# A change to a kernel

A Trainium2 kernel in raw Bass. Each change is traced through the code before it is run; then its result is given, and at the end why.

## The inputs

The reference program's inputs, by name, type and shape:

~~~text
x: float32 [16, 128, 512]
ctx_512: float32 [16, 128, 128]
L0_xattn_q_norm_w: float32 [512]
L0_xattn_k_norm_w: float32 [128]
L0_xattn_w_out: float32 [512, 512]
L0_ffn_w_up_q: int32 [2048, 512]
L0_ffn_w_up_scale: float32 [2048, 8]
L0_ffn_b_up: float32 [2048]
L0_ffn_w_up_lora_a: float32 [512, 16]
L0_ffn_w_up_lora_b: float32 [16, 2048]
L0_ffn_w_down_q: int32 [512, 2048]
L0_ffn_w_down_scale: float32 [512, 32]
L0_ffn_b_down: float32 [512]
L0_ffn_w_down_lora_a: float32 [2048, 16]
L0_ffn_w_down_lora_b: float32 [16, 512]
~~~

## The kernel

This version passes the check below. Parts that the changes do not touch are left out, as marked.

~~~python
from contextlib import ExitStack
import concourse.bass as bass
import numpy as np
from concourse import mybir
F32 = mybir.dt.float32
F32R = mybir.dt.float32r
F16 = mybir.dt.float16
I32 = mybir.dt.int32
ALU = mybir.AluOpType
ACT = mybir.ActivationFunctionType
AXX = mybir.AxisListType.X
P = 128
EPS = 1e-5
SCALE_STEPS = 17
XN_SCALE = 1024.0
Q_TOP, K_TOP = 2.0 ** 10, 2.0 ** 11
# ... lines 17 to 39 stand in the diff
    B, T, C = x.shape
    CK = ctx.shape[2]
    HD, NG = 32, 4
    NN = C // HD // NG
    H = wuq.shape[0]
    R = wua.shape[1]
    KC, HC = C // P, H // P
    HG = 4
# ... lines 48 to 59 stand in the diff
        def sem(name):
            return es.enter_context(nc.semaphore(name))
        wu_hi, wu_lo = sb("wu_hi", [P, KC, H], F16), sb("wu_lo", [P, KC, H], F16)
        wd_hi, wd_lo = sb("wd_hi", [P, HC, C], F16), sb("wd_lo", [P, HC, C], F16)
        wo_hi, wo_lo = sb("wo_hi", [P, NN, C], F32R), sb("wo_lo", [P, NN, C], F32R)
# ... lines 65 to 69 left out
        x2_hi = x2[:, 0:1024].bitcast(F16).rearrange("p (h t) -> p h t", h=HC)
        x2_lo = x2[:, 1024:2048].bitcast(F16).rearrange("p (h t) -> p h t", h=HC)
# ... lines 72 to 81 left out
        qw_bc, kw_bc = high_area[:, 2368:2368 + C], high_area[:, 2880:2880 + CK]
        R3 = 3 * R
# ... lines 84 to 91 left out
        cw, sw = sb("cw", [P, C]), sb("sw", [P, C])
        cwk, swk = sb("cwk", [P, CK]), sb("swk", [P, CK])
        tabs = sb("tabs", [P, 2 * P + 2 * HD])
        ident, mask = tabs[:, 0:P], tabs[:, P:2 * P]
        cos_s, sin_s = tabs[:, 2 * P:2 * P + HD], tabs[:, 2 * P + HD:]
# ... lines 97 to 106 left out
        ident16, minus16 = sb("ident16", [P, P], F16), sb("minus16", [P, P], F16)
# ... lines 108 to 114 left out
        arg, inv = sb("arg", [P, 2, 2]), sb("inv", [P, 2, 2])
        arg2, inv2 = sb("arg2", [P, 2]), sb("inv2", [P, 2])
        minus_half = sb("minus_half", [P, 2])
        nmax = sb("nmax", [P, 2, NN * NG])
        rsum, rinv = sb("rsum", [P, 2, NN * NG]), sb("rinv", [P, 2, NN * NG])
        s_up, s_dn = sb("s_up", [P, HC, C // QB]), sb("s_dn", [P, KC, H // QB])
        b_up = sb("b_up", [P, HC])
# ... lines 122 to 124 left out
        kap = sb("kap", [P, 8])
        su, sd = sb("su", [P, 1]), sb("sd", [P, 1])
        wmax, wpow2, wsq = sb("wmax", [P, 2]), sb("wpow2", [P, 2]), sb("wsq", [P, 2])
        arg_mul, arg_add, score_scale = sb("arg_mul", [P, 2]), sb("arg_add", [P, 2]), sb("score_scale", [P, 1])
        def bank(name):
            return es.enter_context(nc.psum_tensor(name, [P, 512], F32))
# ... lines 131 to 137 stand in the diff
        wq_in = [sem(f"wq_in{i}") for i in range(4)]
        down_bias_in, b_flat_in = sem("down_bias_in"), sem("b_flat_in")
        x_in = [sem(f"x_in{i}") for i in range(RING)]
# ... lines 141 to 145 left out
        scale_steps, scales_ready = sem("scale_steps"), sem("scales_ready")
        tables_ready, pool_consts = sem("tables_ready"), sem("pool_consts")
        norm_scale_steps = sem("norm_scale_steps")
        bias_scaled = sem("bias_scaled")
        a_high, a_low, b_high, b_low = sem("a_high"), sem("a_low"), sem("b_high"), sem("b_low")
        ident_cast, minus_cast, b_turned = sem("ident_cast"), sem("minus_cast"), sem("b_turned")
# ... lines 152 to 155 left out
        w_turned, w_high, w_rest, w_low = sem("w_turned"), sem("w_high"), sem("w_rest"), sem("w_low")
        x_stats, x_moments, ctx_sq = sem("x_stats"), sem("x_moments"), sem("ctx_sq")
        norm_args, norms = sem("norm_args"), sem("norms")
# ... lines 159 to 168 left out
        xn2_ready, xn2_turned, xn_high, xn_low = sem("xn2_ready"), sem("xn2_turned"), sem("xn_high"), sem("xn_low")
        up_done, x2_high, x2_low = sem("up_done"), sem("x2_high"), sem("x2_low")
        ff_read, down_done, down_read, y_base = sem("ff_read"), sem("down_done"), sem("down_read"), sem("y_base")
# ... lines 172 to 174 left out
            v = v.rearrange("p (h s d) -> p h s d", s=2, d=HD // 2)
            return v[:, :, ::-1, :] if swap else v
        def scale_of(t):
# ... lines 178 to 213 stand in the diff
            def load_batch(n):
                c = n % RING
                if n >= RING:
                    sp.wait_ge(x1_ready, n - RING + 1)
                sp.dma_start(xt[:, c, :], x[n]).then_inc(x_in[c], 16)
                if n >= RING:
                    sp.wait_ge(heads_out, n - RING + 1)
                sp.dma_start(kvt[:, c, :], ctx[n]).then_inc(kv_in[c], 16)
            def load_group(g):
                if g >= 4:
                    sp.wait_ge(w_turned, 4 * (g - 3))
                src = wuq_v[g] if g < 4 else wdq_v[g - 4]
                sp.dma_start(stage_i[:, g % 4], src).then_inc(wq_in[g % 4], 16)
            def store(n):
# ... lines 228 to 245 stand in the diff
            load_batch(3)
            sp.dma_start(bd_bc[:], bd.rearrange("(a n) -> a n", a=1).broadcast_to([P, C])).then_inc(down_bias_in, 16)
            sp.wait_ge(parts_empty, 2)
            for s in range(SLOTS):
                n = at(s, R_KLOW)
                if n is not None:
                    sp.wait_ge(k_low, n + 1)
                    sp.wait_ge(k_high, n + 1)
                    if n > 0:
                        sp.wait_ge(scores, 4 * n)
                    sp.dma_start_transpose(kT[:], k3[:].rearrange("p g a d -> p (g a d)")).then_inc(k_turned, 16)
                n = at(s, R_QLOW)
                if n is not None:
                    sp.wait_ge(q_low, n + 1)
                    sp.wait_ge(q_high, n + 1)
                    if n > 0:
                        sp.wait_ge(scores, 4 * n)
# ... lines 263 to 275 left out
        def _(pool):
# ... lines 277 to 280 left out
            pool.memset(minus_half[:], -0.5).then_inc(pool_consts, 1)
            pool.memset(ones8[:], 1.0).then_inc(pool_consts, 1)
            def rotary_tables(*tables):
                for dst, w, tab, swap in tables:
                    n = w.shape[1] // HD
                    pool.tensor_tensor(halves(dst[:], False), halves(w, swap),
                                       tab.rearrange("p (s d) -> p s d", s=2).unsqueeze(1).broadcast_to([P, n, 2, HD // 2]),
                                       ALU.mult).then_inc(tables_ready, 1)
            def dequant(t):
                g, j = divmod(t, 4)
                v, vi = stage[:, g % 4, j, :], stage_i[:, g % 4, j, :]
                pool.wait_ge(wq_in[g % 4], 16 * (g // 4 + 1))
                pool.tensor_scalar(v, vi, -7.5, 1.0, ALU.add, ALU.mult).then_inc(deq_g1, 1)
                pool.wait_ge(deq_g1, t + 1 - len([u for u in DVE_TILES if u < t]))
# ... lines 295 to 300 stand in the diff
                kv = kvt[:, c, :]
                if n > 0:
                    pool.wait_ge(k_low, n)
                pool.tensor_tensor(k_cos[:], kv, cwk[:], ALU.mult).then_inc(k_parts, 1)
                pool.tensor_tensor(halves(k_sin[:], False), halves(kv, True), halves(swk[:], False),
# ... lines 306 to 316 stand in the diff
                    if n is not None:
                        p = n % 2
                        pool.wait_ge(inv_sums, 4 * n + m + 1)
                        pool.tensor_tensor(pr[:, m], pr[:, m],
                                           rinv[:, p, 4 * m:4 * m + 4].unsqueeze(2).broadcast_to([P, NG, P]),
                                           ALU.mult).then_inc(probs, 1)
            def cosines(s):
                n = at(s, R_COSINES)
                if n is not None:
                    pool.wait_ge(x_centred, n + 1)
                    if n > 0:
                        pool.wait_ge(q_ready, n)
                    pool.tensor_tensor(t_cos[:], xc[:], cw[:], ALU.mult).then_inc(q_cos, 1)
            def norm_and_residual(s):
                n = at(s, R_POW2)
                if n is not None:
                    p = n % 2
                    pool.wait_ge(arg2_ready, n + 1)
                    pool.tensor_tensor(inv2[:, p:p + 1], arg2[:, p:p + 1], minus_half[:, 0:1],
                                       ALU.pow).then_inc(norm2, 1)
                n = at(s, R_NORM2)
                if n is not None:
# ... lines 339 to 341 left out
                    pool.wait_ge(x1_ready, n + 1)
                    if n >= 2:
                        pool.wait_ge(y_out[p], 16 * (n // 2))
# ... lines 345 to 368 stand in the diff
                          wda.rearrange("(c p) r -> p c r", p=P)).then_inc(scales_in, 16)
            act.dma_start(b_nat[:], bu.rearrange("(c p) -> c p", p=P)).then_inc(scales_in, 16)
            def order_wout():
                act.wait_ge(wout_in, 16)
                for j in range(KC):
                    act.activation(wo_nat[:, j, :].rearrange("p (n g d) -> p n g d", g=NG, d=HD),
                                   wo_raw[:, j, :].rearrange("p (g n d) -> p n g d", g=NG, d=HD),
                                   ACT.Copy).then_inc(wo_ordered, 1)
# ... lines 377 to 392 stand in the diff
                    act.wait_ge(a_turned, i + 1)
                    act.activation(dst, ff[i % 2][0:R3, :].bitcast(F16)[:, 0:n], ACT.Copy).then_inc(a_copied, 1)
# ... lines 395 to 405 stand in the diff
                    act.wait_ge(q_ready, n + 1)
                    if n > 0:
                        act.wait_ge(q_turned, 16 * n)
                    act.activation(q3[:, :, 0:3:2, :], q[:].rearrange("p (h d) -> p h d", d=HD).unsqueeze(2)
                                   .broadcast_to([P, NN * NG, 2, HD]), ACT.Copy).then_inc(q_high, 1)
            def split_heads_out(s):
                n = at(s, R_OSPLIT)
                if n is not None:
                    act.wait_ge(heads_out, n + 1)
                    act.activation(oT_hi[:].rearrange("p n t -> p (n t)"), tb[1][:], ACT.Copy).then_inc(o_high, 1)
            def exponentials(s):
                for m in range(NN):
                    n = at(s, R_EXP[m])
                    if n is not None:
                        p = n % 2
                        act.wait_ge(row_max, 4 * n + m + 1)
                        for g in range(NG):
                            j = 4 * m + g
                            last = act.activation(pr[:, m, g, :], pr[:, m, g, :], ACT.Exp,
# ... lines 425 to 436 stand in the diff
                    if n > 0:
# ... lines 438 to 449 stand in the diff
                    act.activation(xnT_hi[:, n % 2], kxb[:].rearrange("p (k t) -> p k t", k=KC),
                                   ACT.Copy, scale=XN_SCALE).then_inc(xn_high, 1)
            def hidden_high(s):
# ... lines 453 to 485 stand in the diff
                return pe.matmul(dst, src, ident[0:src.shape[0], 0:src.shape[0]], is_transpose=True, **kw)
            def spread_tops():
                pe.wait_ge(tops_ready, 7)
                turn(sbk[1][0:8, 0:P], tops[:], start=True, stop=True).then_inc(tops_turned, 1)
                pe.wait_ge(pool_consts, 2)
                pe.wait_ge(diag8_ready, 1)
                pe.matmul(tb[0][:, 0:8], ones8[:], diag8[:], start=True, stop=True).then_inc(tops_spread, 1)
            def wout_turn(m):
# ... lines 494 to 498 left out
                for j in range(KC):
                    last = turn(tb[m % 2][:, P * j:P * j + P], wo_nat[:, j, P * m:P * m + P], start=True, stop=True)
                last.then_inc(wo_turned, 1)
            def lora_turn():
# ... lines 503 to 505 left out
                for i, chunks in enumerate((range(0, 4), range(4, 12), range(12, 20))):
                    if i == 2:
                        pe.wait_ge(a_copied, 1)
                    for j, b in enumerate(chunks):
                        last = pe.transpose(ff[i % 2][0:R3, 64 * j:64 * j + 64].bitcast(F16),
                                            a_parts[:, b].rearrange("p k r -> p (k r)"), ident16[:])
                    last.then_inc(a_turned, 1)
# ... lines 513 to 525 stand in the diff
                    a, b = a_dn3[:, P * (t - UP_TILES):P * (t - UP_TILES) + P], b_dn3[:]
                pe.matmul(bank[:], a, b, start=True, stop=False, skip_group_check=True)
                if j == 0:
                    by_dve = len([u for u in DVE_TILES if u < 4 * g + 4])
                    pe.wait_ge(deq_v, by_dve)
                    pe.wait_ge(deq_g, 4 * g + 4 - by_dve)
                for i in range(4):
                    last = turn(bank[:, P * i:P * i + P], stage[:, g % 4, i, P * j:P * j + P],
                                start=False, stop=(i == 3), skip_group_check=True)
                last.then_inc(w_turned, 1)
            def weights_rest(t):
                if t == 0:
# ... lines 538 to 544 stand in the diff
                    if n is not None:
                        pe.wait_ge(probs, 4 * n + m + 1)
                        if m >= 2:
                            pe.wait_ge(probsT, 4 * n + m - 1)
                        elif n == 0:
                            pe.wait_ge(wo_low, NN - 1 + m)
# ... lines 551 to 554 left out
                        for g in range(NG):
                            last = turn(tb[m % 2][:, P * g:P * g + P], pr[:, m, g, :], start=True, stop=True)
                        last.then_inc(probs_turned, 1)
# ... lines 558 to 565 stand in the diff
            def products(s):
                for m in range(NN):
                    n = at(s, R_SCORES[m])
                    if n is not None:
                        if m == 0:
                            pe.wait_ge(q_turned, 16 * n + 16)
                            pe.wait_ge(k_turned, 16 * n + 16)
                            if n == 0:
                                pe.wait_ge(bias_scaled, 1)
                        if 4 * n + m >= 2:
                            pe.wait_ge(masked, 4 * n + m - 1)
                        for g in range(NG):
                            last = pe.matmul(sbk[m % 2][:, P * g:P * g + P], qT[0:HD3, 4 * m + g, :], kT[0:HD3, g, :],
                                             start=True, stop=True)
                        last.then_inc(scores, 1)
                n = at(s, R_PV)
                if n is not None:
                    pe.wait_ge(probsT, 4 * n + 4)
                    for g in range(NG):
                        d = slice(HD * g, HD * g + HD)
                        last = pe.matmul(tb[1][d, :], kvt[:, n % RING, d], prT[:, g].rearrange("p n t -> p (n t)"),
                                         start=True, stop=True)
                    last.then_inc(heads_out, 1)
                n = at(s, R_PROJ)
                if n is not None:
                    pe.wait_ge(o_low, n + 1)
                    if n == 0:
                        pe.wait_ge(wo_low, NN)
                    terms = ((oT_hi, wo_hi), (oT_lo, wo_hi), (oT_hi, wo_lo))
                    for i, (a, b) in enumerate(terms):
                        for m in range(NN):
                            last = pe.matmul(tb[0][:], a[:, m, :], b[:, m, :],
                                             start=(i == 0 and m == 0), stop=(i == 2 and m == NN - 1))
                    last.then_inc(projected, 1)
            def feed_forward(s):
                for g in range(4):
                    n = at(s, R_UP, g)
                    if n is not None:
                        if g == 0:
# ... lines 605 to 611 stand in the diff
                            cols = slice(P * (HG * g + h), P * (HG * g + h) + P)
                            for m in range(KC):
                                for i, (a, b) in enumerate(terms):
                                    last = pe.matmul(bank[:, P * h:P * h + P], a[:, m, cols], b[:, p, m, :],
                                                     start=(h == 0 and m == 0 and i == 0), stop=(m == KC - 1 and i == 2),
                                                     skip_group_check=True)
                        last.then_inc(up_done, 1)
                for part in range(4):
                    n = at(s, R_DOWN, part)
                    if n is not None:
                        if part == 0:
                            pe.wait_ge(*down_free[n])
                        pe.wait_ge(x2_low, 4 * n + part + 1)
                        if n == 0:
                            pe.wait_ge(w_low, UP_TILES + 4 * part + 4)
                        terms = ((x2_hi, wd_hi), (x2_lo, wd_hi), (x2_hi, wd_lo))
                        for h in range(HG * part, HG * part + HG):
                            for i, (a, b) in enumerate(terms):
                                last = pe.matmul(ff[down_bank[n]][:], a[:, h, :], b[:, h, :],
                                                 start=(h == 0 and i == 0), stop=(h == HC - 1 and i == 2))
# ... lines 632 to 656 stand in the diff
            def link(ins, wait=True):
                step[0] += 1
                ins.then_inc(scale_steps, 1)
                if wait:
                    dve.wait_ge(scale_steps, step[0])
            def norm_scales():
                done = [0]
                def link(ins, wait=True):
                    done[0] += 1
                    ins.then_inc(norm_scale_steps, 1)
                    if wait:
                        dve.wait_ge(norm_scale_steps, done[0])
                dve.wait_ge(norm_w_in, 16 * 2)
                for j, w in enumerate((qw_bc, kw_bc)):
# ... lines 671 to 678 left out
            def find_tops():
                dve.memset(tops[:], 0.0).then_inc(tops_zero, 1)
                dve.wait_ge(tops_zero, 1)
                dve.wait_ge(scales_in, 16 * 5)
                dve.wait_ge(b_flat_in, 16 * 2)
                for j, v in enumerate((s_up[:].rearrange("p a b -> p (a b)"), s_dn[:].rearrange("p a b -> p (a b)"),
                                       a_nat[:, 0:KC * R], a_nat[:, KC * R:], b_up_flat, b_dn_flat, b_nat[:])):
                    dve.tensor_reduce(tops[0:v.shape[0], j:j + 1], v, AXX, ALU.max,
                                      apply_absolute_value=True).then_inc(tops_ready, 1)
            def spread_tops():
                dve.wait_ge(tops_turned, 1)
                dve.tensor_reduce(top8[:], sbk[1][0:8, 0:P], AXX, ALU.max).then_inc(top8_ready, 1)
                dve.wait_ge(top8_ready, 1)
                dve.tensor_scalar(diag8[:], ident[0:8, 0:8], top8[:], None, ALU.mult).then_inc(diag8_ready, 1)
                dve.wait_ge(tops_spread, 1)
                dve.tensor_scalar(tops_all[:], tb[0][:, 0:8], 1.0, None, ALU.mult).then_inc(tops_taken, 1)
# ... lines 695 to 717 left out
            def lora_a_low():
                dve.wait_ge(a_high, 2)
                for cols, chunks, kx in ((slice(0, KC * R), slice(0, KC), 2), (slice(KC * R, None), slice(KC, None), 3)):
                    dve.scalar_tensor_tensor(a_parts[:, chunks, 1, :], a_nat[:, cols].rearrange("p (c r) -> p c r", r=R),
                                             kap[:, kx:kx + 1], a_parts[:, chunks, 0, :],
                                             ALU.mult, ALU.subtract).then_inc(a_low, 1)
            def lora_b_low(pieces):
                rows = slice(2 * R, R3)
                for i, (dst, src, kx) in tuple(enumerate(b_pieces))[pieces]:
                    dve.wait_ge(b_high, i + 1)
                    dve.scalar_tensor_tensor(dst[rows], src[rows], kap[rows, kx:kx + 1], dst[rows],
                                             ALU.mult, ALU.subtract).then_inc(b_low, 1)
# ... lines 730 to 756 left out
            def hidden(s):
                for g in range(4):
                    n = at(s, R_UP, g + 1)
                    if n is not None:
                        dve.wait_ge(up_done, 4 * n + g + 1)
                        if 4 * n + g >= 2:
                            dve.wait_ge(x2_high, 4 * n + g - 1)
                        dve.scalar_tensor_tensor(z[:, g % 2], ff[up_bank[n, g]][:].rearrange("p (h t) -> p h t", h=HG), su[:],
                                                 b_up[:, HG * g:HG * g + HG].unsqueeze(2).broadcast_to([P, HG, P]),
                                                 ALU.mult, ALU.add).then_inc(ff_read, 1)
# ... lines 767 to 774 left out
            def input_stats(s):
                n = at(s, R_STATS)
                if n is not None:
                    dve.wait_ge(x_in[n % RING], 16 * (n // RING + 1))
                    dve.bn_stats(stats[:, n % 2, :], xt[:, n % RING, :]).then_inc(x_stats, 1)
            def input_moments(s):
                n = at(s, R_STATS)
                if n is not None:
                    p = n % 2
                    dve.wait_ge(ctx_sq, n + 1)
                    dve.wait_ge(x_stats, n + 1)
                    dve.tensor_scalar(arg[:, p, 1:2], ssq[:, p:p + 1], arg_mul[:, 1:2], arg_add[:, 1:2],
                                      ALU.mult, ALU.add).then_inc(norm_args, 1)
                    dve.bn_aggr(mv[:, p, :], stats[:, p, :]).then_inc(x_moments, 1)
                    dve.wait_ge(x_moments, n + 1)
                    dve.tensor_scalar(arg[:, p, 0:1], mv[:, p, 1:2], arg_mul[:, 0:1], arg_add[:, 0:1],
                                      ALU.mult, ALU.add).then_inc(norm_args, 1)
            def centre(s):
                n = at(s, R_CENTRE)
                if n is not None:
                    p = n % 2
                    dve.wait_ge(norms, n + 1)
                    if n > 0:
# ... lines 798 to 803 stand in the diff
                    if n == 0:
                        dve.wait_ge(tables_ready, 4)
                    dve.tensor_tensor(halves(t_sin[:], False), halves(xc[:], True), halves(sw[:], False),
                                      ALU.mult).then_inc(q_sin, 1)
            def residual(s):
                n = at(s, R_X1)
# ... lines 810 to 822 left out
            def mask_and_max(s):
                for m in range(NN):
                    n = at(s, R_MASK[m])
                    if n is not None:
                        p = n % 2
                        dve.wait_ge(scores, 4 * n + m + 1)
                        dve.scalar_tensor_tensor(pr[:, m], sbk[m % 2][:].rearrange("p (g t) -> p g t", g=NG), score_scale[:],
                                                 mask.unsqueeze(1).broadcast_to([P, NG, P]),
                                                 ALU.mult, ALU.add).then_inc(masked, 1)
                        dve.wait_ge(masked, 4 * n + m + 1)
                        dve.tensor_reduce(nmax[:, p, 4 * m:4 * m + 4], pr[:, m], AXX, ALU.min).then_inc(row_max, 1)
            def queries(s):
                n = at(s, R_QLOW)
                if n is not None:
                    dve.wait_ge(q_high, n + 1)
                    dve.tensor_tensor(q3[:, :, 1, :], q[:].rearrange("p (h d) -> p h d", d=HD), q3[:, :, 0, :],
                                      ALU.subtract).then_inc(q_low, 1)
            def attention_late(s):
# ... lines 841 to 852 left out
                if n is not None:
# ... lines 854 to 857 left out
                    dve.tensor_scalar(xn2[:], x1[:, p, :], mv2[:, p, 0:1], inv2[:, p:p + 1],
                                      ALU.subtract, ALU.mult).then_inc(xn2_ready, 1)
                n = at(s, R_TURN2)
                if n is not None:
                    dve.wait_ge(xn_high, n + 1)
                    dve.scalar_tensor_tensor(xnT_lo[:, n % 2], kxb[:].rearrange("p (k t) -> p k t", k=KC),
                                             XN_SCALE, xnT_hi[:, n % 2], ALU.mult, ALU.subtract).then_inc(xn_low, 1)
            def result(s):
                n = at(s, R_RESULT)
                if n is not None:
# ... lines 868 to 870 left out
                    dve.scalar_tensor_tensor(y[:, p, :], ff[down_bank[n]][:], sd[:], y[:, p, :],
                                             ALU.mult, ALU.add).then_inc(down_read, 1)
# ... lines 873 to 908 stand in the diff
def shape_tables(T=128, HD=32, theta=10000.0):
    f = np.float32
# ... lines 911 to 917 left out
def kernel(**inputs):
# ... lines 919 to 923 left out
    for name, a in [(n, inputs[n]) for n in _INS] + list(shape_tables().items()):
# ... lines 925 to 931 left out
~~~

## The check

Each version is built for the chip and then run in the instruction-level simulator with its race detector on. The run must end, and the outputs must be finite and agree with the reference within bounds. A version can fail by a data race, a semaphore race, a deadlock, NaN or inf, wrong values, a read of memory that it has not written, or a refusal by the build. The simulator fills memory that was never written with NaN and refuses most reads of bytes that still belong to an earlier tile.

## Change 1, to the kernel above

~~~diff
--- before.py
+++ after.py
@@ -17,23 +17,23 @@
 W_TOP, A_TOP, X2_TOP = 2.0 ** 13, 2.0 ** 10, 2.0 ** 14
 BIG = 1e30
 PERIOD = 8
-R_STATS, R_CENTRE, R_SINES, R_COSINES, R_ROPE = (0, 1), (1, 2), (1, 3), (1, 4), (2, 6)
-R_KSPLIT, R_KLOW = (1, 3), (1, 4)
-R_QSPLIT, R_QLOW = (2, 7), (2, 8)
-R_SCORES = ((4, 11), (5, 12), (6, 13), (7, 14))
-R_MASK = ((5, 12), (6, 13), (7, 14), (8, 15))
-R_EXP = ((6, 13), (7, 14), (8, 15), (9, 16))
-R_PROBS = ((7, 14), (8, 15), (9, 16), (10, 17))
-R_PT = ((8, 15), (9, 16), (10, 17), (11, 18))
-R_PV, R_OSPLIT, R_PROJ, R_X1, R_POW2, R_NORM2, R_TURN2 = (12, 20), (13, 21), (13, 21), (14, 22), (14, 23), (15, 24), (16, 25)
-R_UP, R_DOWN = (18, 26), (22, 30)
-R_RESULT = (26, 34)
+R_STATS, R_CENTRE, R_SINES, R_COSINES, R_ROPE = (0, 3, 8, 12), (1, 4, 9, 13), (1, 4, 10, 14), (1, 4, 10, 15), (2, 5, 12, 17)
+R_KSPLIT, R_KLOW = (1, 4, 10, 14), (1, 5, 11, 15)
+R_QSPLIT, R_QLOW = (2, 5, 12, 18), (2, 6, 13, 19)
+R_SCORES = ((4, 8, 16, 23), (4, 9, 17, 24), (5, 10, 18, 25), (5, 11, 19, 26))
+R_MASK = R_SCORES
+R_EXP = ((5, 9, 17, 24), (5, 10, 18, 25), (6, 11, 19, 26), (6, 12, 20, 27))
+R_PROBS = ((6, 10, 18, 25), (6, 11, 19, 26), (7, 12, 20, 27), (7, 13, 21, 28))
+R_PT = ((7, 11, 19, 26), (7, 12, 20, 27), (8, 13, 21, 28), (8, 14, 22, 29))
+R_PV, R_OSPLIT, R_PROJ, R_X1 = (9, 16, 24, 32), (9, 16, 24, 32), (10, 17, 25, 33), (10, 17, 25, 33)
+R_POW2, R_NORM2, R_TURN2 = (10, 17, 26, 34), (11, 18, 27, 35), (12, 19, 28, 36)
+R_UP, R_DOWN, R_RESULT = (13, 21, 29, 37), (17, 25, 33, 41), (21, 29, 37, 45)
 UP_TILES, DOWN_TILES = 16, 16
 TILES = UP_TILES + DOWN_TILES
-TILE_AT = tuple(2 + (3 * t) // 4 if t < UP_TILES else 14 + (t - 16) // 2 if t < 26 else t - 7 for t in range(TILES))
-DEQ_LEAD = 4
-DVE_TILES = tuple(range(0, TILES, 2))
-WOUT_AT = 4
+TILE_AT = (3, 3, 4, 4, 5, 5, 6, 6, 7, 8, 8, 9, 10, 10, 11, 11, 12, 12, 13, 13, 14, 14, 15, 15, 16, 16, 17, 17, 18, 18, 19, 19)
+DEQ_AT = (2, 2, 2, 2, 3, 3, 4, 4, 5, 5, 6, 6, 7, 8, 8, 9, 9, 10, 10, 11, 11, 12, 12, 13, 13, 13, 14, 14, 15, 15, 16, 16)
+DVE_TILES = (0, 1, 2, 4, 5, 6, 8, 10, 12, 14, 16, 18, 20, 22, 24, 26, 28, 30)
+WOUT_AT = 3
 RING = 4
 def build(nc, x, ctx, qw, kw, wo, wuq, wus, bu, wua, wub, wdq, wds, bd, wda, wdb,
           tabs_d, out):
@@ -48,12 +48,12 @@
     QB = 64
     SC = float(np.float32(1.0) / np.sqrt(np.float32(HD)))
     assert T == P and CK == P and B == 16 and HC == 16 and KC == 4 and NN == 4
-    SLOTS = PERIOD * (B - 2) + R_RESULT[1] + 1
+    SLOTS = PERIOD * (B - 4) + R_RESULT[3] + 1
     def at(s, r, after=0):
-        if s - after == r[0]:
-            return 0
-        n, rest = divmod(s - after - r[1], PERIOD)
-        return n + 1 if rest == 0 and 0 <= n < B - 1 else None
+        if s - after in r[0:3]:
+            return r.index(s - after)
+        n, rest = divmod(s - after - r[3], PERIOD)
+        return n + 3 if rest == 0 and 0 <= n < B - 3 else None
     with ExitStack() as es:
         def sb(name, shape, dt=F32):
             return es.enter_context(nc.sbuf_tensor(name, shape, dt))
@@ -131,7 +131,7 @@
         ff = [bank("ff0"), bank("ff1")]
         sbk = [bank("sb0"), bank("sb1")]
         tb = [bank("tb0"), bank("tb1")]
-        kxb = bank("kxb")
+        wb, kxb = bank("wb"), bank("kxb")
         norm_w_in = sem("norm_w_in")
         consts_in, scales_in, wout_in = sem("consts_in"), sem("scales_in"), sem("wout_in")
         b_in = sem("b_in")
@@ -178,36 +178,38 @@
             g, j = divmod(t, 4)
             v = s_up[:, t, :] if g < 4 else s_dn[:, j, 8 * (g - 4):8 * (g - 4) + 8]
             return v.unsqueeze(2).broadcast_to([P, 8, QB])
+        def tile_bank(t):
+            return kxb if t % 2 else wb
         def tiles_at(s):
             return [t for t in range(TILES) if TILE_AT[t] == s]
         def tiles_to_dequantise(s):
-            return [t for t in range(TILES) if max(TILE_AT[4 * (t // 4)] - DEQ_LEAD + t % 4, 1) == s]
+            return [t for t in range(TILES) if DEQ_AT[t] == s]
         b_pieces = ((b_up3[:, 0:512], b_up_in[:, 0:512], 4), (b_up3[:, 512:], b_up_in[:, 512:], 4),
                     (b_dn3[:], b_dn_in, 5))
-        tile_bank, up_bank, down_bank, up_taken = {}, {}, {}, {}
-        tile_free, up_free, down_free = {}, {}, {}
-        freed_by = [None, None]
-        taken, last_bank, down_holds = 0, 1, None
+        tile_free, turn_free, up_bank, up_free, down_bank, down_free = {}, {}, {}, {}, {}, {}
+        freed_by, last_bank, last_turn = [None, None], 1, None
         for s in range(SLOTS):
+            n = at(s, R_TURN2)
+            if n is not None:
+                turn_free[n] = last_turn
+                last_turn = (xn_low, n + 1)
             for t in tiles_at(s):
-                last_bank = 1 - down_holds if down_holds is not None else 1 - last_bank
-                tile_bank[t], tile_free[t] = last_bank, freed_by[last_bank]
-                freed_by[last_bank] = (w_low, t + 1)
+                if t % 2:
+                    tile_free[t] = last_turn
+                    last_turn = (w_low, t + 1)
+                else:
+                    tile_free[t] = (w_low, t - 1) if t > 0 else None
             for g in range(4):
                 n = at(s, R_UP, g)
                 if n is not None:
-                    down_holds = None
                     last_bank = 1 - last_bank
                     up_bank[n, g], up_free[n, g] = last_bank, freed_by[last_bank]
-                    taken += 1
-                    up_taken[n, g] = taken
-                    freed_by[last_bank] = (ff_read, taken)
+                    freed_by[last_bank] = (ff_read, 4 * n + g + 1)
             n = at(s, R_DOWN)
             if n is not None:
                 last_bank = 1 - last_bank
                 down_bank[n], down_free[n] = last_bank, freed_by[last_bank]
                 freed_by[last_bank] = (down_read, n + 1)
-                down_holds = last_bank
         block = es.enter_context(nc.Block())
         @block.sync
         def _(sp):
@@ -228,18 +230,17 @@
                 sp.wait_ge(down_read, n + 1)
                 sp.dma_start(out[n], y[:, n % 2, :]).then_inc(y_out[n % 2], 16)
             load_batch(0)
-            sp.dma_start(s_up[:], wus.rearrange("(c p) b -> p c b", p=P)).then_inc(scales_in, 16)
-            sp.dma_start(s_dn[:], wds.rearrange("(c p) b -> p c b", p=P)).then_inc(scales_in, 16)
             for src, dst in ((kw, kw_bc), (qw, qw_bc)):
                 n = src.shape[0]
                 sp.dma_start(dst, src.rearrange("(a n) -> a n", a=1).broadcast_to([P, n])).then_inc(norm_w_in, 16)
+            sp.dma_start(s_dn[:], wds.rearrange("(c p) b -> p c b", p=P)).then_inc(scales_in, 16)
             load_group(0)
             for i in range(3):
                 sp.dma_start(b_up_in[R * i:R * i + R], wub).then_inc(b_in, 16)
                 sp.dma_start(b_dn_in[R * i:R * i + R], wdb).then_inc(b_in, 16)
-            load_batch(1)
             load_group(1)
             sp.dma_start(wo_raw, wo.rearrange("(j p) c -> p j c", p=P)).then_inc(wout_in, 16)
+            load_batch(1)
             load_group(2)
             load_group(3)
             load_batch(2)
@@ -295,6 +296,10 @@
                 pool.wait_ge(scales_ready, 2)
                 pool.tensor_tensor(v.rearrange("p (b c) -> p b c", c=QB), v.rearrange("p (b c) -> p b c", c=QB),
                                    scale_of(t), ALU.mult).then_inc(deq_g, 1)
+            def norm_factors(n):
+                p = n % 2
+                pool.wait_ge(norm_args, 2 * n + 2)
+                pool.tensor_tensor(inv[:, p, :], arg[:, p, :], minus_half[:], ALU.pow).then_inc(norms, 1)
             def keys(n):
                 c, p = n % RING, n % 2
                 pool.wait_ge(kv_in[c], 16 * (n // RING + 1))
@@ -306,11 +311,14 @@
                                    ALU.mult).then_inc(k_parts, 1)
                 pool.wait_ge(k_parts, 2 * n + 2)
                 pool.tensor_tensor(k_sum[:], k_cos[:], k_sin[:], ALU.add).then_inc(k_summed, 1)
-                pool.wait_ge(norm_args, 2 * n + 2)
-                pool.tensor_tensor(inv[:, p, :], arg[:, p, :], minus_half[:], ALU.pow).then_inc(norms, 1)
                 pool.wait_ge(norms, n + 1)
                 pool.wait_ge(k_summed, n + 1)
                 pool.tensor_tensor(k[:], k_sum[:], inv[:, p, 1:2].broadcast_to([P, CK]), ALU.mult).then_inc(k_ready, 1)
+            def lora_b_high():
+                pool.wait_ge(scale_steps, SCALE_STEPS)
+                pool.wait_ge(b_in, 16 * 6)
+                for dst, src, kx in b_pieces:
+                    pool.tensor_scalar(dst, src, kap[0:R3, kx:kx + 1], None, ALU.mult).then_inc(b_high, 1)
             def probabilities(s):
                 for m in range(NN):
                     n = at(s, R_PROBS[m])
@@ -345,24 +353,30 @@
                     pool.tensor_tensor(y[:, p, :], x1[:, p, :], bd_bc[:], ALU.add).then_inc(y_base, 1)
             pool.wait_ge(norm_w_in, 16 * 2)
             pool.wait_ge(consts_in, 16)
-            rotary_tables((cwk, kw_bc, cos_s, False), (swk, kw_bc, sin_s, True))
-            pool.wait_ge(tables_ready, 2)
+            rotary_tables((cwk, kw_bc, cos_s, False), (swk, kw_bc, sin_s, True), (cw, qw_bc, cos_s, False))
+            pool.wait_ge(pool_consts, 1)
+            norm_factors(0)
+            rotary_tables((sw, qw_bc, sin_s, True),)
+            pool.wait_ge(tables_ready, 4)
+            cosines(1)
             keys(0)
-            rotary_tables((cw, qw_bc, cos_s, False), (sw, qw_bc, sin_s, True))
-            pool.wait_ge(tables_ready, 4)
+            lora_b_high()
             for s in range(1, SLOTS):
                 probabilities(s)
-                cosines(s)
+                if s > 1:
+                    cosines(s)
                 for t in tiles_to_dequantise(s):
                     if t not in DVE_TILES:
                         dequant(t)
                 n = at(s, R_STATS)
                 if n is not None:
+                    norm_factors(n)
                     keys(n)
                 norm_and_residual(s)
         @block.scalar
         def _(act):
             act.dma_start(tabs[:], tabs_d).then_inc(consts_in, 16)
+            act.dma_start(s_up[:], wus.rearrange("(c p) b -> p c b", p=P)).then_inc(scales_in, 16)
             act.dma_start(a_nat[:, 0:KC * R].rearrange("p (c r) -> p c r", r=R),
                           wua.rearrange("(c p) r -> p c r", p=P)).then_inc(scales_in, 16)
             act.dma_start(a_nat[:, KC * R:].rearrange("p (c r) -> p c r", r=R),
@@ -377,16 +391,13 @@
             def wout_high(m):
                 act.wait_ge(wo_turned, m + 1)
                 act.activation(wo_hi[:, m, :], tb[m % 2][:], ACT.Copy).then_inc(wo_high, 1)
-            def lora_high():
+            def lora_a_high():
                 act.wait_ge(scale_steps, SCALE_STEPS)
                 for cols, chunks, kx in ((slice(0, KC * R), slice(0, KC), 2), (slice(KC * R, None), slice(KC, None), 3)):
                     src = a_nat[:, cols].rearrange("p (c r) -> p c r", r=R)
                     act.activation(a_parts[:, chunks, 0:3:2, :],
                                    src.unsqueeze(2).broadcast_to([P, src.shape[1], 2, R]),
                                    ACT.Identity, scale=kap[:, kx:kx + 1]).then_inc(a_high, 1)
-                act.wait_ge(b_in, 16 * 6)
-                for dst, src, kx in b_pieces:
-                    act.activation(dst, src, ACT.Identity, scale=kap[0:R3, kx:kx + 1]).then_inc(b_high, 1)
             def lora_copy():
                 for i, dst in enumerate((a_up3[:], a_dn3[:, 0:1024], a_dn3[:, 1024:2048])):
                     n = 1024 if i else 512
@@ -395,11 +406,11 @@
             def weights(t):
                 act.wait_ge(w_turned, t + 1)
                 dst = wu_hi[:, t % 4, 512 * (t // 4):512 * (t // 4) + 512] if t < UP_TILES else wd_hi[:, t - UP_TILES, :]
-                act.activation(dst, ff[tile_bank[t]][:], ACT.Copy).then_inc(w_high, 1)
+                act.activation(dst, tile_bank(t)[:], ACT.Copy).then_inc(w_high, 1)
             def weights_low(t):
                 act.wait_ge(w_rest, t + 1)
                 dst = wu_lo[:, t % 4, 512 * (t // 4):512 * (t // 4) + 512] if t < UP_TILES else wd_lo[:, t - UP_TILES, :]
-                act.activation(dst, ff[tile_bank[t]][:], ACT.Copy).then_inc(w_low, 1)
+                act.activation(dst, tile_bank(t)[:], ACT.Copy).then_inc(w_low, 1)
             def split_queries(s):
                 n = at(s, R_QSPLIT)
                 if n is not None:
@@ -425,12 +436,13 @@
                                                   bias=nmax[:, p, j:j + 1], scale=-1.0,
                                                   accum_out=rsum[:, p, j:j + 1])
                         last.then_inc(exps, 1)
-            def attention(s):
+            def squares(s):
                 n = at(s, R_STATS)
                 if n is not None:
                     act.wait_ge(kv_in[n % RING], 16 * (n // RING + 1))
                     act.activation(sq_junk[:], kvt[:, n % RING, :], ACT.Square,
                                    accum_out=ssq[:, n % 2:n % 2 + 1]).then_inc(ctx_sq, 1)
+            def split_keys(s):
                 n = at(s, R_KSPLIT)
                 if n is not None:
                     act.wait_ge(k_ready, n + 1)
@@ -438,12 +450,14 @@
                         act.wait_ge(k_turned, 16 * n)
                     act.activation(k3[:, :, 0:2, :], k[:].rearrange("p (g d) -> p g d", d=HD).unsqueeze(2)
                                    .broadcast_to([P, NG, 2, HD]), ACT.Copy).then_inc(k_high, 1)
+            def copy_probabilities(s):
                 for m in range(NN):
                     n = at(s, R_PT[m])
                     if n is not None:
                         act.wait_ge(probs_turned, 4 * n + m + 1)
                         act.activation(prT[:, :, m, :], tb[m % 2][:].rearrange("p (g t) -> p g t", g=NG),
                                        ACT.Copy).then_inc(probsT, 1)
+            def turned_second_norm(s):
                 n = at(s, R_TURN2)
                 if n is not None:
                     act.wait_ge(xn2_turned, n + 1)
@@ -453,33 +467,35 @@
                 for g in range(4):
                     n = at(s, R_UP, g + 1)
                     if n is not None:
-                        act.wait_ge(ff_read, up_taken[n, g])
+                        act.wait_ge(ff_read, 4 * n + g + 1)
                         act.activation(x2_hi[:, HG * g:HG * g + HG, :], z[:, g % 2], ACT.Relu).then_inc(x2_high, 1)
             for s in range(SLOTS):
-                if s == 1:
-                    lora_high()
+                hidden_high(s)
+                squares(s)
+                split_heads_out(s)
+                turned_second_norm(s)
+                split_keys(s)
+                split_queries(s)
                 if s == 2:
+                    lora_a_high()
+                if s == 3:
                     lora_copy()
-                hidden_high(s)
-                split_heads_out(s)
-                split_queries(s)
-                ts = tiles_at(s)
-                for i, t in enumerate(ts):
+                copy_probabilities(s)
+                exponentials(s)
+                for t in tiles_at(s):
                     weights(t)
-                    if i > 0:
+                    if t > 0:
                         weights_low(t - 1)
-                attention(s)
-                for t in ts[-1:]:
-                    weights_low(t)
+                if s == TILE_AT[-1] + 1:
+                    weights_low(TILES - 1)
+                if s == WOUT_AT - 1:
+                    order_wout()
+                if WOUT_AT <= s < WOUT_AT + NN:
+                    wout_high(s - WOUT_AT)
                 if s == 0:
                     act.wait_ge(consts_in, 16)
                     act.activation(ident16[:], ident, ACT.Copy).then_inc(ident_cast, 1)
                     act.activation(minus16[:], ident, ACT.Copy, scale=-1.0).then_inc(minus_cast, 1)
-                if s == WOUT_AT - 1:
-                    order_wout()
-                if WOUT_AT <= s < WOUT_AT + NN:
-                    wout_high(s - WOUT_AT)
-                exponentials(s)
         @block.tensor
         def _(pe):
             def turn(dst, src, **kw):
@@ -513,13 +529,13 @@
             def weights(t):
                 if t < 2:
                     pe.wait_ge(a_copied, 3)
-                else:
+                if tile_free[t]:
                     pe.wait_ge(*tile_free[t])
                 g, j = divmod(t, 4)
                 if t in (0, UP_TILES // 4):
                     pe.wait_ge(b_high, 1 if t == 0 else 3)
                     pe.wait_ge(b_low, 1 if t == 0 else 3)
-                bank = ff[tile_bank[t]]
+                bank = tile_bank(t)
                 if t < UP_TILES:
                     a, b = a_up3[:, P * j:P * j + P], b_up3[:, 512 * g:512 * g + 512]
                 else:
@@ -538,7 +554,7 @@
                     pe.wait_ge(minus_cast, 1)
                 pe.wait_ge(w_high, t + 1)
                 hi = wu_hi[:, t % 4, 512 * (t // 4):512 * (t // 4) + 512] if t < UP_TILES else wd_hi[:, t - UP_TILES, :]
-                pe.matmul(ff[tile_bank[t]][:], minus16[:], hi, start=False, stop=True, skip_group_check=True).then_inc(w_rest, 1)
+                pe.matmul(tile_bank(t)[:], minus16[:], hi, start=False, stop=True, skip_group_check=True).then_inc(w_rest, 1)
             def turns(s):
                 for m in range(NN):
                     n = at(s, R_PT[m])
@@ -558,8 +574,8 @@
                 n = at(s, R_TURN2)
                 if n is not None:
                     pe.wait_ge(xn2_ready, n + 1)
-                    if n > 0:
-                        pe.wait_ge(xn_low, n)
+                    if turn_free[n]:
+                        pe.wait_ge(*turn_free[n])
                     for m in range(KC):
                         last = turn(kxb[:, P * m:P * m + P], xn2[:, P * m:P * m + P], start=True, stop=True)
                     last.then_inc(xn2_turned, 1)
@@ -605,7 +621,8 @@
                             pe.wait_ge(xn_low, n + 1)
                         if n == 0:
                             pe.wait_ge(w_low, 4 * g + 4)
-                        pe.wait_ge(*up_free[n, g])
+                        if up_free[n, g]:
+                            pe.wait_ge(*up_free[n, g])
                         bank, p = ff[up_bank[n, g]], n % 2
                         terms = ((wu_hi, xnT_hi), (wu_hi, xnT_lo), (wu_lo, xnT_hi))
                         for h in range(HG):
@@ -632,25 +649,24 @@
                         if part == 3:
                             last.then_inc(down_done, 1)
             for s in range(SLOTS):
+                products(s)
                 turns(s)
                 if s == 0:
                     pe.wait_ge(consts_in, 16)
                     pe.wait_ge(scales_in, 16 * 5)
                     turn(sbk[0][:, 0:HC], b_nat[:], start=True, stop=True).then_inc(b_turned, 1)
                     spread_tops()
-                if s == 1:
+                if s == 2:
                     lora_turn()
-                ts = tiles_at(s)
-                for i, t in enumerate(ts):
+                for t in tiles_at(s):
                     weights(t)
-                    if i > 0:
+                    if t > 0:
                         weights_rest(t - 1)
+                if s == TILE_AT[-1] + 1:
+                    weights_rest(TILES - 1)
                 if WOUT_AT <= s < WOUT_AT + NN:
                     wout_turn(s - WOUT_AT)
                 feed_forward(s)
-                for t in ts[-1:]:
-                    weights_rest(t)
-                products(s)
         @block.vector
         def _(dve):
             step = [0]
@@ -798,6 +814,7 @@
                         dve.wait_ge(q_cos, n)
                     dve.tensor_scalar(xc[:], xt[:, n % RING, :], mv[:, p, 0:1], inv[:, p, 0:1],
                                       ALU.subtract, ALU.mult).then_inc(x_centred, 1)
+            def sines(s):
                 n = at(s, R_SINES)
                 if n is not None:
                     dve.wait_ge(x_centred, n + 1)
@@ -873,36 +890,34 @@
             for s in range(SLOTS):
                 result(s)
                 sums_and_rope(s)
+                hidden(s)
+                input_stats(s)
+                if s == 0:
+                    find_tops()
+                    norm_scales()
+                input_moments(s)
+                if s == 0:
+                    spread_tops()
+                centre(s)
                 if s == 1:
                     find_scales()
+                sines(s)
+                mask_and_max(s)
+                queries(s)
+                attention_late(s)
+                if s == 2:
+                    lora_a_low()
+                    dve.wait_ge(b_turned, 1)
+                    dve.tensor_scalar(b_up[:], sbk[0][:, 0:HC], kap[:, 6:7], None, ALU.mult).then_inc(bias_scaled, 1)
+                residual(s)
                 for t in tiles_to_dequantise(s):
                     if t in DVE_TILES:
                         dequant(t)
-                if s == 1:
-                    lora_a_low()
-                    dve.wait_ge(b_turned, 1)
-                    dve.tensor_scalar(b_up[:], sbk[0][:, 0:HC], kap[:, 6:7], None, ALU.mult).then_inc(bias_scaled, 1)
                 if WOUT_AT < s <= WOUT_AT + NN:
                     wout_low(s - WOUT_AT - 1)
-                hidden(s)
-                if s == 0:
-                    input_stats(s)
-                    norm_scales()
-                    input_moments(s)
-                    find_tops()
-                    spread_tops()
-                else:
-                    input_stats(s)
-                    centre(s)
-                residual(s)
-                mask_and_max(s)
-                queries(s)
                 hidden_low(s)
-                if s > 0:
-                    input_moments(s)
-                attention_late(s)
-                if s in (1, 2):
-                    lora_b_low(slice(0, 1) if s == 1 else slice(1, 3))
+                if s in (2, 3):
+                    lora_b_low(slice(0, 1) if s == 2 else slice(1, 3))
 _INS = ["x", "ctx_512", "L0_xattn_q_norm_w", "L0_xattn_k_norm_w", "L0_xattn_w_out",
         "L0_ffn_w_up_q", "L0_ffn_w_up_scale", "L0_ffn_b_up", "L0_ffn_w_up_lora_a", "L0_ffn_w_up_lora_b",
         "L0_ffn_w_down_q", "L0_ffn_w_down_scale", "L0_ffn_b_down", "L0_ffn_w_down_lora_a", "L0_ffn_w_down_lora_b"]
~~~

### Trace

1. The diff in order, without judgement.
- Schedule constants: every `R_*` becomes a 4-tuple, `R_MASK = R_SCORES`, and `TILE_AT`, `DEQ_AT`, `DVE_TILES`, `WOUT_AT = 3` are new.
- `SLOTS` and `at`: three explicit first batches, then period 8.
- Banks: a new PSUM bank `wb`; `tile_bank(t)` is `kxb` for odd t, `wb` for even t; tiles leave `ff`.
- Bookkeeping: `turn_free`, `tile_free`, `up_free`, `down_free`; `up_taken` goes.
- SP: DMA order; `s_up` load moves to ACT.
- Pool: `norm_factors` split out, `lora_b_high` moved from ACT, `cosines(1)` hoisted.
- ACT: functions split, loop reordered; `weights_low(t - 1)` carried across slots.
- PE: `if tile_free[t]`, `turn_free`, `if up_free`; `products` moved first; `weights_rest(t - 1)` carried across slots.
- DVE: `sines` split from `centre`; loop reordered.

2. Banks. `ff0, ff1, sb0, sb1, tb0, tb1, wb, kxb` make 8 tensors of [P, 512] F32, 2 KiB each. The Trainium skill's PSUM page gives 8 banks of 2 KiB per partition, so the total fits exactly.

3. DMA counts. `scales_in` receives `s_dn` on SP, and `s_up`, two `a_nat` parts and `b_nat` on ACT: five increments of 16. The waits are `16 * 5`, the full total, so the change of queue does not matter.

4. Slot 0 to 1, Pool against DVE. Does the hoisted `cosines(1)` block its own producer? It waits `x_centred >= 1`, from DVE `centre` in slot 1, which waits `norms >= 1`. Pool runs `norm_factors(0)` earlier, after `norm_args >= 2`, given by DVE `input_moments(0)` in slot 0. That needs `ctx_sq`, from ACT `squares(0)`. DVE `sines` in slot 1 needs `tables_ready >= 4`, and Pool issues all four tables before `cosines(1)`. `lora_b_high` waits `scale_steps`, produced by `find_scales` in DVE slot 1 after `centre`. No cycle there. `norm_factors` reads `minus_half`, with `pool.wait_ge(pool_consts, 1)` in front; lines 277 to 280 are left out.

5. Slot 2, LoRA parts. ACT runs `split_queries` (needs `q_ready`, from DVE `sums_and_rope`, first in DVE slot 2) and then `lora_a_high`. DVE `queries` waits `q_high`, already ahead on ACT; `lora_a_low` waits `a_high >= 2`. PE `lora_turn` in slot 2 needs ACT's `a_copied >= 1`, which is `lora_copy` in ACT slot 3, fed by `a_turned >= 1`; nothing in ACT's printed path between waits on later PE work beyond that. It advances.

6. First tiles, slot 3. Tiles 0 and 1 have `tile_free` None and wait `a_copied, 3`. PE order in slot 3: `weights(0)`, `weights(1)`, `weights_rest(0)`. Slot 4: `weights(2)` waits `(w_low, 1)`; tile 0's rest has been issued, and ACT does `weights(1)` then `weights_low(0)`. Then `weights_rest(1)`, then `weights(3)` with `(w_low, 2)`: rest(1) precedes it. For these tiles the even/odd alternation closes, since tile t needs the rest and low copy of tile t-2, and that rest is issued just after `weights(t-1)`.

7. `ff` first use. `up_free` is None for the first two up groups. The last earlier readers of `ff` are the `lora_copy` activations; PE waited for `a_copied >= 3` before tile 0, so the copies are finished. Order holds.

8. Does the sharing of `kxb` between odd tiles and the second norm's turn keep the same discipline? The turn for batch 0 is at slot `R_TURN2[0] = 12`. Counting `TILE_AT`: tiles 0 to 7 at 3,3,4,4,5,5,6,6; tile 8 at 7; tiles 9 and 10 at 8; 11 at 9; 12 and 13 at 10; 14 and 15 at 11; 16 and 17 at 12. In the bookkeeping at s = 12, `n = at(s, R_TURN2)` gives 0 and is handled before the tiles of that slot. The last odd tile seen is 15, with `last_turn = (w_low, t + 1)`. Hence `turn_free[0] = (w_low, 16)`.

9. Who makes the 16th `w_low`? `weights_low(15)` on ACT, which begins `act.wait_ge(w_rest, t + 1)`, that is `w_rest >= 16`. The 16th `w_rest` comes from PE `weights_rest(15)`. Where is that issued? In slot 11 the PE loop is: `weights(14)`, `weights_rest(13)`, `weights(15)`, `weights_rest(14)`. The old trailing `for t in ts[-1:]: weights_rest(t)` has been removed. So `weights_rest(15)` belongs to slot 12, after `weights(16)`.

10. PE order in slot 12 is `products(s)`, `turns(s)`, then the tile loop. The turn is printed inside `turns`, ahead of `def products`: `if turn_free[n]: pe.wait_ge(*turn_free[n])`. PE therefore stops at `w_low >= 16` before it issues `weights_rest(15)`. At that point at most 15 rests have been issued, so `w_rest` is at most 15. ACT cannot pass `weights_low(15)`, `w_low` stays at most 15, and PE's own queue holds the only increment behind the wait. Could another instruction raise `w_low`? Only `weights_low` increments it in the printed text, once per tile in order, so tiles 0 to 14 give 15. The Trainium skill's TensorE page allows only LDWEIGHTS to be pulled ahead while matmuls keep program order, and `weights_rest(15)` is a matmul, so nothing frees the wait.

11. Could the cycle be avoided by `xn2_ready` or by the ACT order? `xn2_ready` stands before the wait in PE and does not alter it. On ACT, slot 12 `turned_second_norm` comes first and waits `xn2_turned >= 1`, which PE gives only after the turn; so ACT is held even before `weights(16)` and `weights_low(15)`. That is a second edge in the same cycle.

12. Other turns, briefly. Batch 1's turn is at slot 19: the last odd tile in slot 18 is 29, giving `(w_low, 30)`, while `weights_rest(29)` follows `weights(30)` in slot 19. The same shape recurs, later than the first. Batch 2, at slot 28, comes after all tiles and would be free of it.

13. Earlier failures. For slots 3 to 11 the printed waits on `wb` and `kxb` order write, high copy, rest and low copy. `sbk[0]` is read for `b_up` before scores through `bias_scaled`, and the first scores also need transposed q and k. The output turns use `tb` through left-out lines 494 to 498, which cannot be judged. No race was found ahead of slot 12. The cycle is certain on every schedule: PE and ACT should stop in slot 12, the other engines starve, and the forecast is a hang.

Verdict before the run: it deadlocks (chance of passing: 4 in 100).

### Result

The version deadlocked.

~~~text
DeadlockException: Deadlock detected!
simulate(): machine quiescent with 21 timeline(s) still parked — deadlock:
  core 0 I-108: parked on SemWait { wait: SyncWait { sync_type: semaphore, id: 170, ant_name: Some("q_low"), wait_mode: sem_ge_imm, wait_value: Some(3), wait_reg: None }, receive_overhead_ns: 0 }
  core 0 I-2031: parked on SemWait { wait: SyncWait { sync_type: semaphore, id: 153, ant_name: Some("w_low"), wait_mode: sem_ge_imm, wait_value: Some(16), wait_reg: None }, receive_overhead_ns: 29 }
  core 0 I-429: parked on SemWait { wait: SyncWait { sync_type: semaphore, id: 177, ant_name: Some("inv_sums"), wait_mode: sem_ge_imm, wait_value: Some(8), wait_reg: None }, receive_overhead_ns: 35 }
  core 0 I-7430: parked on SemWait { wait: SyncWait { sync_type: semaphore, id: 192, ant_name: Some("xn_high"), wait_mode: sem_ge_imm, wait_value: Some(1), wait_reg: None }, receive_overhead_ns: 7 }
[cut]
~~~

## Trying a fix

Steps 8 to 10 found it: I-2031 is PE's `w_low` >= 16 ahead of `weights_rest(15)`, and `xn_high` >= 1 is DVE behind step 11's ACT stop. The cut list hides ACT. Giving even tiles `kxb` also mends slot 19; tiles 14 and 28 finish beforehand.

~~~diff
--- before.py
+++ after.py
@@ -180,5 +180,5 @@
             return v.unsqueeze(2).broadcast_to([P, 8, QB])
         def tile_bank(t):
-            return kxb if t % 2 else wb
+            return wb if t % 2 else kxb
         def tiles_at(s):
             return [t for t in range(TILES) if TILE_AT[t] == s]
@@ -195,9 +195,9 @@
                 last_turn = (xn_low, n + 1)
             for t in tiles_at(s):
-                if t % 2:
+                if t % 2 == 0:
                     tile_free[t] = last_turn
                     last_turn = (w_low, t + 1)
                 else:
-                    tile_free[t] = (w_low, t - 1) if t > 0 else None
+                    tile_free[t] = (w_low, t - 1) if t > 1 else None
             for g in range(4):
                 n = at(s, R_UP, g)
~~~

The turns now wait for `w_low` 15 and 29, whose rests and low copies stand in slots 11 and 18 on PE and ACT. Tiles 16 and 30 wait for `xn_low` 1 and 2 ahead of rests 15 and 29, but nothing printed that makes `xn_low` needs those rests. The bank total stays eight. The remaining risk is a fault after slot 12 that the hang hid, such as SP's load order in lines left out. Chance of passing: 80 in 100.

The patched version passed the check.

The pass confirms that the parity swap cures the hang; the `t > 1` hunk was not tested alone and the patched version was not run on a chip. The change's plan stays. `weights(16)` and `weights(30)`, rather than tiles 17 and 31, now wait for `xn_low`, so rests 15 and 29 also stand behind those waits. Issuing rest and low of tiles 15 and 29 in slots 11 and 18, on PE and on ACT, is another place to mend.

## Why change 1 failed

The rule comes from the code: each queue runs in program order, so a wait cannot be met when a step that it needs, directly or through another engine, stands behind it in the same queue. Here ACT makes the 16th `w_low`, but only after PE's `weights_rest(15)`, which stands behind PE's wait. In the original kernel `for t in ts[-1:]` issued the last rest in its own slot, and `kxb` carried no tiles.

A chip would hang too: the Trainium skill's TensorE page lets only LDWEIGHTS move ahead, and MATMULs stay in order (not run).

The trace in hindsight. Steps 8 to 10 decided it. One false detail is in step 11: "`turned_second_norm` comes first". It is fourth in ACT's slot, after `hidden_high`, `squares` and `split_heads_out`, and `squares` has work there because `R_STATS` includes 12; it does still precede the tile loop, so the second edge stands. Step 12's recurrence at slot 19 with `(w_low, 30)` is right on recount (not run); in the patched version that turn waits for `(w_low, 29)`, made in slot 18. Steps 4 and 13 touch left-out lines without resting the verdict on them.

To carry over. When a change moves steps later in a queue, find every wait that needs them, directly or through another engine, and check that none stands ahead of them in that queue. A PSUM bank that gains a second user is one source of such waits.
